# A change to a kernel

A Trainium2 kernel in Tile for eight cores. Each change is traced through the code before it is run; then its result is given, and at the end why.

## The inputs

From the reference program:

~~~python
kernel_name = 'mk_xattn_ffn_d1_seqx_r4_24dd10'
~~~

The reference program's inputs, by name, type and shape, before any split over the cores:

~~~text
x: bfloat16 [4, 512, 512]
ctx_512: bfloat16 [4, 512, 128]
L0_ffn_gate_w: bfloat16 [8, 512]
L0_ffn_w1: bfloat16 [8, 512, 352]
L0_ffn_w2: bfloat16 [8, 352, 512]
L0_ffn_w3: bfloat16 [8, 512, 352]
L0_ffn_sw1: bfloat16 [512, 352]
L0_ffn_sw2: bfloat16 [352, 512]
L0_ffn_sw3: bfloat16 [512, 352]
~~~

## The kernel

This version passes the check below.

~~~python
import concourse.bass as bass
import concourse.tile as tile
from concourse import mybir
from concourse.libnrt import PhysicalAddress, get_dma_mask_from_physical, logical_to_physical_core_id
BF = mybir.dt.bfloat16
F32 = mybir.dt.float32
I32 = mybir.dt.int32
U32 = mybir.dt.uint32
ACT = mybir.ActivationFunctionType
OP = mybir.AluOpType
PE, ACTE, DVE, POOL, SP = (mybir.EngineType.PE, mybir.EngineType.Activation, mybir.EngineType.DVE,
                           mybir.EngineType.Pool, mybir.EngineType.SP)
NB = 2
NG = 8
D = 16
E = 512
T = 512
H = 352
HP = 384
NE = 8
CAP = 64
NOV = 3
def input_shard_spec():
    return {
        "x": (("core_a", "core_b"), "hbm", None),
        "ctx_512": (("core_a", "core_b"), None, None),
    }
def kernel(tc: tile.TileContext, ins: dict, outs: list) -> None:
    nc = tc.nc
    x, ctx = ins["x"], ins["ctx_512"]
    gate_w = ins["L0_ffn_gate_w"]
    w1, w3, w2 = ins["L0_ffn_w1"], ins["L0_ffn_w3"], ins["L0_ffn_w2"]
    sw1, sw3, sw2 = ins["L0_ffn_sw1"], ins["L0_ffn_sw3"], ins["L0_ffn_sw2"]
    out = outs[0]
    with (
        tc.sbuf_pool(name="const", bufs=1) as cp,
        tc.sbuf_pool(name="work", bufs=2) as wp,
        tc.sbuf_pool(name="pexp", bufs=3) as pp,
        tc.psum_pool(name="ps_s", bufs=2) as ps_s,
        tc.psum_pool(name="ps_m", bufs=1) as ps_m,
        tc.psum_pool(name="ps_h", bufs=2) as ps_h,
    ):
        x_sb = cp.tile([128, NB, E], BF, name="x_sb")
        c_sb = cp.tile([128, 4, 128], BF, name="c_sb")
        g_sb = cp.tile([8, E], BF, name="g_sb")
        xr = x[0].rearrange("(b p) e -> b p e", p=128)
        nc.sync.dma_start(out=x_sb[:, 0, :], in_=xr[0])
        nc.scalar.dma_start(out=c_sb[:], in_=ctx[0].rearrange("(c p) e -> p c e", p=128))
        nc.sync.dma_start(out=x_sb[:, 1, :], in_=xr[1])
        nc.sync.dma_start(out=g_sb[:], in_=gate_w[:, :])
        w1s = cp.tile([128, 4, (NE + 1) * HP], BF, name="w1s")
        w3s = cp.tile([128, 4, (NE + 1) * HP], BF, name="w3s")
        w2s = cp.tile([128, NE + 1, 3, E], BF, name="w2s")
        for e in (NE, *range(NE)):
            a1, a3, a2 = (sw1, sw3, sw2) if e == NE else (w1[e], w3[e], w2[e])
            nc.sync.dma_start(out=w1s[:, :, e * HP:e * HP + H], in_=a1.rearrange("(p c) h -> p c h", c=4))
            nc.sync.dma_start(out=w3s[:, :, e * HP:e * HP + H], in_=a3.rearrange("(p c) h -> p c h", c=4))
            nc.sync.dma_start(out=w2s[:, e, 0:2, :], in_=a2[0:256].rearrange("(c p) d -> p c d", p=128))
            nc.sync.dma_start(out=w2s[0:96, e, 2, :], in_=a2[256:352])
        ones = cp.tile([128, 128], BF, name="ones")
        nc.gpsimd.memset(ones[:], 1.0)
        ident = cp.tile([128, 128], BF, name="ident")
        nc.gpsimd.affine_select(out=ident[:], in_=ones[:], compare_op=OP.is_equal, fill=0.0,
                                base=0, pattern=[[-1, 128]], channel_multiplier=1)
        kx = cp.tile([128, 4, NG, 32], BF, name="kx")
        nc.gpsimd.memset(kx[:, :, :, 16:32], 0.0)
        nc.gpsimd.memset(kx[:, :, :, 16:17], 1.0)
        nc.vector.tensor_copy(kx[:, :, :, 0:16], c_sb[:].rearrange("p c (g d) -> p c g d", d=16))
        xq = cp.tile([128, NB, 2, 4, 4, 32], BF, name="xq")
        for G in range(2):
            nc.gpsimd.memset(xq[:, 0, G, :, :, 16:32], 0.0)
        def late_constants():
            for G in range(2):
                nc.gpsimd.memset(xq[:, 1, G, :, :, 16:32], 0.0)
            nc.gpsimd.iota(iota8[:], pattern=[[1, 8]], base=0, channel_multiplier=0,
                           allow_small_or_imprecise_dtypes=True)
            nc.gpsimd.iota(slots[:], pattern=[[1, CAP]], base=1, channel_multiplier=0,
                           allow_small_or_imprecise_dtypes=True)
            nc.gpsimd.affine_select(out=tri[:], in_=ones[:], compare_op=OP.is_ge, fill=0.0,
                                    base=0, pattern=[[1, 128]], channel_multiplier=-1)
            nc.gpsimd.memset(ovp[:], 0.0)
            for w in (w1s, w3s):
                nc.gpsimd.memset(w[:].rearrange("p c (e h) -> p c e h", h=HP)[:, :, :, H:HP], 0.0)
        iota8 = cp.tile([128, 8], F32, name="iota8")
        slots = cp.tile([128, CAP], BF, name="slots")
        tri = cp.tile([128, 128], BF, name="tri")
        ovp = cp.tile([128, NB, 4, 16], F32, name="ovp")
        def rstd_of(var, tag):
            v = wp.tile([128, 1], F32, tag=tag + "v")
            vh = wp.tile([128, 1], F32, tag=tag + "vh")
            yi = wp.tile([128, 1], I32, tag=tag + "yi")
            a = wp.tile([128, 1], F32, tag=tag + "a")
            ys = [wp.tile([128, 1], F32, tag=tag + f"y{i}", name=f"{tag}y{i}") for i in range(3)]
            nc.vector.tensor_scalar(v[:], var, 1e-5, None, OP.add)
            nc.vector.tensor_scalar(yi[:], v[:].bitcast(I32), 1, None, OP.arith_shift_right)
            nc.vector.tensor_scalar(vh[:], v[:], 0.5, None, OP.mult)
            nc.vector.tensor_scalar(ys[0][:].bitcast(I32), yi[:], -1.0, float(0x5F3759DF), OP.mult, OP.add)
            y = ys[0]
            for i in (1, 2):
                nc.vector.tensor_scalar(a[:], y[:], y[:], vh[:], OP.mult, OP.mult)
                nc.vector.tensor_scalar(ys[i][:], a[:], 1.5, y[:], OP.subtract, OP.mult)
                y = ys[i]
            return y
        def layernorm(src, dsts, tag):
            st = wp.tile([128, 6], F32, tag=tag + "st")
            mv = wp.tile([128, 2], F32, tag=tag + "mv")
            nc.vector.bn_stats(st[:], src)
            nc.vector.bn_aggr(mv[:], st[:])
            r = rstd_of(mv[:, 1:2], tag)
            for dst, part in dsts:
                nc.vector.tensor_scalar(dst, part, mv[:, 0:1], r[:], OP.subtract, OP.mult)
        kT = cp.tile([128, 2, T], BF, name="kT")
        qT = cp.tile([128, NB, 2, 4, 128], BF, name="qT")
        def k_transposes():
            for G in range(2):
                tp = ps_h.tile([128, T], BF, tag="h", name="tpk")
                for c in range(4):
                    nc.tensor.transpose(tp[:, c * 128:(c + 1) * 128], kx[:, c, G * 4:G * 4 + 4, :], ident[:])
                nc.scalar.copy(kT[:, G], tp[:])
        def q_norm(b):
            xv = x_sb[:, b, :].rearrange("p (G r i d) -> p G i r d", G=2, r=4, i=4)
            layernorm(x_sb[:, b, :], [(xq[:, b, G, :, :, 0:16], xv[:, G]) for G in range(2)], "n")
        def q_transposes(b, split):
            for G in range(2):
                tp = ps_h.tile([128, 4, 128], BF, tag="h", name="tpq")
                for i in range(4):
                    nc.tensor.transpose(tp[:, i, :], xq[:, b, G, i].rearrange("p r d -> p (r d)"), ident[:])
                (nc.scalar.copy if split and G else nc.vector.tensor_copy)(qT[:, b, G], tp[:])
        K2_LIMIT = 182.0
        ALL_SAFE = 0x45800000
        flag = cp.tile([1, 1], F32, name="flag")
        safe = []
        def guard_flag():
            sq = wp.tile([128, 32, 16], F32, tag="sq", bufs=1)
            mt = wp.tile([128, 32], F32, tag="mt", bufs=1)
            fl = wp.tile([128, 32], BF, tag="fl", bufs=1)
            cv = c_sb[:].rearrange("p c (g d) -> p (c g) d", d=16)
            nc.gpsimd.tensor_tensor(sq[:], cv, cv, OP.mult)
            w = 8
            while w > 1:
                nc.gpsimd.tensor_tensor(sq[:, :, 0:w], sq[:, :, 0:w], sq[:, :, w:2 * w], OP.add)
                w //= 2
            nc.gpsimd.tensor_tensor(mt[:], sq[:, :, 0], sq[:, :, 1], OP.add)
            nc.gpsimd.tensor_scalar(fl[:], mt[:], K2_LIMIT, None, OP.is_le)
            yield
            fp = ps_h.tile([1, 32], F32, tag="h", name="fp")
            nc.tensor.matmul(fp[:], lhsT=ones[:, 0:1], rhs=fl[:], start=True, stop=True)
            nc.vector.tensor_reduce(flag[:], fp[:], axis=mybir.AxisListType.X, op=OP.add)
            safe.append(nc.values_load(flag[0:1, 0:1].bitcast(I32), engines=[PE, DVE], min_val=0, max_val=ALL_SAFE,
                                       skip_runtime_bounds_check_because="it counts among 128 * 32"))
        def guard(b):
            with tc.If(safe[0] < ALL_SAFE):
                mx = wp.tile([128, 2, 4, 4], F32, tag="mx", bufs=1)
                for half in range(2):
                    for i in range(4):
                        for p in range(2):
                            s_ps = ps_s.tile([128, 2, T], F32, tag="s", name="g_ps")
                            for rr in range(2):
                                r0 = 32 * (2 * p + rr)
                                nc.tensor.matmul(s_ps[:, rr, :], lhsT=qT[r0:r0 + 32, b, half, i, :],
                                                 rhs=kT[r0:r0 + 32, half, :], start=True, stop=True)
                            nc.vector.tensor_reduce(mx[:, half, i, 2 * p:2 * p + 2], s_ps[:],
                                                    axis=mybir.AxisListType.X, op=OP.max)
                nc.vector.tensor_scalar(xq[:, b, :, :, :, 16], mx[:], -1.0, None, OP.mult)
                q_transposes(b, False)
        y1 = cp.tile([128, NB, E], F32, name="y1")
        tiles = [(b, half, i, p) for b in range(NB) for half in range(2) for i in range(4) for p in range(2)]
        s_of, p_of, o_of = {}, {}, {}
        def qk(j):
            b, half, i, p = tiles[j]
            s_of[j] = s_ps = ps_s.tile([128, 2, 4, 128], F32, tag="s", name="s_ps")
            for c in range(4):
                for rr in range(2):
                    r0 = 32 * (2 * p + rr)
                    nc.tensor.matmul(s_ps[:, rr, c, :],
                                     lhsT=kT[r0:r0 + 32, half, c * 128:(c + 1) * 128],
                                     rhs=qT[r0:r0 + 32, b, half, i, :],
                                     start=True, stop=True)
        def expo(j):
            p_of[j] = pe = pp.tile([128, 2, 4, 128], BF, tag="p", name="pe")
            nc.scalar.activation(pe[:], s_of.pop(j)[:], ACT.Exp, scale=0.25)
        def pv(j):
            b, half, i, p = tiles[j]
            if (i, p) == (0, 0):
                o_of[0] = ps_m.tile([128, 512], F32, tag="o", name="o_ps")
            o_ps, pe = o_of[0][:, 0:272].rearrange("p (h d) -> p h d", d=17), p_of.pop(j)
            for rr in range(2):
                for c in range(4):
                    nc.tensor.matmul(o_ps[:, (2 * p + rr) * 4 + i, :], lhsT=pe[:, rr, c, :],
                                     rhs=kx[:, c, half * 4 + 2 * p + rr, 0:17], start=(c == 0), stop=(c == 3))
            if (i, p) == (3, 1):
                r = wp.tile([128, 16], F32, tag="r")
                at = wp.tile([128, 16, D], F32, tag="at")
                nc.vector.reciprocal(r[:], o_ps[:, :, 16])
                nc.vector.tensor_tensor(at[:], o_ps[:, :, 0:16], r[:].unsqueeze(2).to_broadcast([128, 16, D]), OP.mult)
                sl = slice(half * 256, half * 256 + 256)
                nc.vector.tensor_tensor(y1[:, b, sl], at[:].rearrange("p h d -> p (h d)"), x_sb[:, b, sl], OP.add)
        gT = cp.tile([128, 4, 8], BF, name="gT")
        def gate_setup():
            tp = ps_h.tile([128, 4, 8], BF, tag="h", name="tpg")
            gr = g_sb[:].rearrange("e (p c) -> e c p", c=4)
            for c in range(4):
                nc.tensor.transpose(tp[:, c, :], gr[:, c, :], ident[0:8, 0:8])
            nc.vector.tensor_copy(gT[:], tp[:])
        ob = cp.tile([128, NB, E], BF, name="ob")
        def block(b):
            n_alloc = [0, 0]
            def bank(shape, dt, name):
                n_alloc[0] += 1
                if b and n_alloc[0] % 2:
                    big = ps_s.tile([128, 2, 4, 128], F32, tag="s", name=name)
                    flat = big[:, 0].rearrange("p c q -> p (c q)")
                    if dt == BF:
                        flat = flat.bitcast(BF)
                else:
                    flat = ps_h.tile([128, 512 if dt == F32 else 1024], dt, tag="h", name=name)[:]
                n = 1
                for s in shape:
                    n *= s
                flat = flat[:, 0:n]
                if len(shape) == 2:
                    return flat.rearrange("p (a b) -> p a b", b=shape[1])
                if len(shape) == 3:
                    return flat.rearrange("p (a b c) -> p a b c", b=shape[1], c=shape[2])
                return flat
            def ybank(name):
                n_alloc[1] += 1
                return ps_m.tile([128, E], F32, tag="o" if b and n_alloc[1] % 2 else "y", name=name)
            evac = nc.scalar.copy if b else nc.vector.tensor_copy
            xn2 = wp.tile([128, E], BF, tag="xn2")
            layernorm(y1[:, b, :], [(xn2[:], y1[:, b, :])], "m")
            xs2 = xn2[:].rearrange("p (d c) -> p c d", c=4)
            yield
            yield
            yield
            x2T = wp.tile([128, 4, 128], BF, tag="x2T")
            tp = bank([4, 128], BF, "tpx")
            for c in range(4):
                nc.tensor.transpose(tp[:, c, :], xs2[:, c, :], ident[:])
            evac(x2T[:], tp)
            yield
            lg = bank([8], F32, "lg")
            for c in range(4):
                nc.tensor.matmul(lg, lhsT=x2T[:, c, :], rhs=gT[:, c, :], start=(c == 0), stop=(c == 3))
            th = wp.tile([128, 8], F32, tag="th")
            s = wp.tile([128, 8], F32, tag="sg")
            m8 = wp.tile([128, 8], F32, tag="m8")
            i8 = wp.tile([128, 8], U32, tag="i8")
            idf = wp.tile([128, 2], F32, tag="idf")
            den = wp.tile([128, 1], F32, tag="den")
            rc = wp.tile([128, 1], F32, tag="rc")
            wk = wp.tile([128, 2], F32, tag="wk")
            e2 = wp.tile([128, 8], F32, tag="e2")
            em = wp.tile([128, 8], BF, tag="em")
            c1 = wp.tile([128, 8], F32, tag="c1")
            cw = wp.tile([128, 8], F32, tag="cw")
            nc.scalar.activation(th[:], lg, ACT.Tanh, scale=0.5)
            nc.vector.tensor_scalar(s[:], th[:], 0.5, 0.5, OP.mult, OP.add)
            nc.vector.max(m8[:], s[:])
            nc.vector.max_index(i8[:], m8[:], s[:])
            nc.vector.tensor_copy(idf[:], i8[:, 0:2])
            nc.vector.tensor_scalar(e2[:], iota8[:], idf[:, 1:2], None, OP.is_equal)
            nc.vector.scalar_tensor_tensor(em[:], iota8[:], idf[:, 0:1], e2[:], OP.is_equal, OP.add)
            nc.vector.tensor_scalar(den[:], m8[:, 0:1], m8[:, 1:2], 1e-20, OP.add, OP.add)
            nc.vector.reciprocal(rc[:], den[:])
            nc.vector.tensor_scalar(wk[:], m8[:, 0:2], rc[:], 1.25, OP.mult, OP.mult)
            nc.vector.tensor_scalar(c1[:], e2[:], wk[:, 1:2], None, OP.mult)
            nc.vector.tensor_scalar(cw[:], iota8[:], idf[:, 0:1], wk[:, 0:1], OP.is_equal, OP.mult)
            nc.gpsimd.tensor_tensor(cw[:], cw[:], c1[:], OP.add)
            hps = {}
            def up(key, w, rhs, e, chunks=range(3)):
                hp = bank([2, len(chunks), w], F32, "hp")
                for i, ws in enumerate((w1s, w3s)):
                    for k, hc in enumerate(chunks):
                        for c in range(4):
                            col = bass.ds(e * HP + hc * 128, 128) if not isinstance(e, int) else \
                                slice(e * HP + hc * 128, e * HP + hc * 128 + 128)
                            nc.tensor.matmul(hp[:, i, k, :], lhsT=ws[:, c, col], rhs=rhs(c),
                                             start=(c == 0), stop=(c == 3))
                hps[key] = hp
            def act(key):
                hp = hps.pop(key)
                n, w = hp.shape[2], hp.shape[3]
                t = wp.tile([128, 3, CAP], F32, tag="t", bufs=3, name="t")
                m1 = wp.tile([128, 3, CAP], F32, tag="m1", bufs=3, name="m1")
                a = wp.tile([128, 3, CAP], BF, tag="a", bufs=6, name="a")
                t, m1, a = [v[:].rearrange("p k w -> p (k w)")[:, 0:n * w].rearrange("p (k w) -> p k w", w=w)
                            for v in (t, m1, a)]
                nc.scalar.activation(t, hp[:, 0], ACT.Tanh, scale=0.5)
                nc.vector.scalar_tensor_tensor(m1, t, 1.0, hp[:, 0], OP.add, OP.mult)
                nc.vector.tensor_tensor(a, m1, hp[:, 1], OP.mult)
                return a
            sh = []
            up("s0", 128, lambda c: x2T[:, c, :], NE, [0])
            yield
            sh.append(act("s0"))
            up("s1", 128, lambda c: x2T[:, c, :], NE, [1])
            yield
            pc = bank([2, 8], F32, "pc")
            nc.tensor.matmul(pc[:, 0, :], lhsT=tri[:], rhs=em[:], start=True, stop=True)
            nc.tensor.matmul(pc[:, 1, :], lhsT=ones[:], rhs=em[:], start=True, stop=True)
            q1 = wp.tile([128, 8], BF, tag="q1")
            cnt = wp.tile([128, 8], F32, tag="cnt")
            P = wp.tile([128, NE, CAP], BF, tag="P")
            Pw = wp.tile([128, NE, CAP], BF, tag="Pw")
            nc.vector.tensor_tensor(q1[:], pc[:, 0, :], em[:], OP.mult)
            for hf in range(2):
                sl = slice(4 * hf, 4 * hf + 4)
                nc.vector.tensor_tensor(P[:, sl], q1[:, sl].unsqueeze(2).to_broadcast([128, 4, CAP]),
                                        slots[:].unsqueeze(1).to_broadcast([128, 4, CAP]), OP.is_equal)
            nc.vector.tensor_copy(cnt[:], pc[:, 1, :])
            nc.gpsimd.tensor_tensor(Pw[:], P[:], cw[:].unsqueeze(2).to_broadcast([128, NE, CAP]), OP.mult)
            sh.append(act("s1"))
            up("s2", 128, lambda c: x2T[:, c, :], NE, [2])
            yield
            ov = ovp[:, b]
            acc = wp.tile([128, 3 * NOV + 1, 8], F32, tag="acc")
            q2 = wp.tile([128, 8], F32, tag="q2")
            oi = wp.tile([1, 4], I32, tag="oi")
            nc.gpsimd.tensor_scalar(acc[:, 3 * NOV], cnt[:], float(CAP), None, OP.is_gt)
            nc.gpsimd.tensor_copy(ov[:, 0, 9:16], acc[:, 3 * NOV, 0:7])
            for k, d in enumerate((1, 2, 4)):
                nc.gpsimd.tensor_tensor(ov[:, k + 1, 8:16], ov[:, k, 8:16], ov[:, k, 8 - d:16 - d], OP.add)
            nc.gpsimd.tensor_scalar(q2[:], q1[:], float(CAP), None, OP.subtract)
            for k in range(NOV):
                sel = wp.tile([128, 8], F32, tag=f"sel{k}")
                nc.gpsimd.tensor_scalar(sel[:], ov[:, 3, 8:16], float(k), None, OP.is_equal)
                nc.gpsimd.tensor_tensor(sel[:], sel[:], acc[:, 3 * NOV], OP.mult)
                nc.gpsimd.tensor_tensor(acc[:, k], sel[:], q2[:], OP.mult)
                nc.gpsimd.tensor_tensor(acc[:, NOV + k], sel[:], cw[:], OP.mult)
                nc.gpsimd.tensor_tensor(acc[:, 2 * NOV + k], sel[:], iota8[:], OP.mult)
            for w in (4, 2, 1):
                nc.gpsimd.tensor_tensor(acc[:, :, 0:w], acc[:, :, 0:w], acc[:, :, w:2 * w], OP.add)
            nc.gpsimd.tensor_copy(oi[:], acc[0:1, 2 * NOV:3 * NOV + 1, 0])
            def gather(p):
                gp = bank([4, 128], F32, "gp")
                for c in range(4):
                    nc.tensor.matmul(gp[:, c, :], lhsT=xs2[:, c, :],
                                     rhs=P[:, 2 * p:2 * p + 2, :].rearrange("p e j -> p (e j)"),
                                     start=True, stop=True)
                xp = wp.tile([128, 4, 2, CAP], BF, tag="xp", bufs=3, name="xp")
                evac(xp[:].rearrange("p c e j -> p c (e j)"), gp)
                return xp
            ysh = ybank("ysh")
            def sdown(k):
                rows = 96 if k == 2 else 128
                nc.tensor.matmul(ysh[:], lhsT=sh[k][0:rows, 0, :], rhs=w2s[0:rows, NE, k, :],
                                 start=(k == 0), stop=(k == 2))
            xps = {0: gather(0)}
            sdown(0)
            sdown(1)
            yield
            sh.append(act("s2"))
            xps[1] = gather(1)
            yield
            y2 = wp.tile([128, E], F32, tag="y2")
            acts, ysb = {}, {}
            wT = wp.tile([128, 4, 128], BF, tag="wT")
            def down(p):
                ys = ybank("ys")
                for hc in range(3):
                    rows = 96 if hc == 2 else 128
                    for k in range(2):
                        nc.tensor.matmul(ys[64 * k:64 * k + 64, :], lhsT=acts[2 * p + k][0:rows, hc, :],
                                         rhs=w2s[0:rows, 2 * p + k, hc, :], start=(hc == 0), stop=(hc == 2))
                ysb[p] = o = wp.tile([128, E], BF, tag="ysb", bufs=4, name="ysb")
                evac(o[:], ys[:])
            def wtrans():
                tw = bank([4, 128], BF, "tw")
                for p in range(4):
                    nc.tensor.transpose(tw[:, p, :], Pw[:, 2 * p:2 * p + 2, :].rearrange("p e j -> p (e j)"), ident[:])
                evac(wT[:], tw)
            for p in range(4):
                up(2 * p, CAP, lambda c: xps[p][:, c, 0, :], 2 * p)
                if p == 0:
                    sdown(2)
                    nc.vector.scalar_tensor_tensor(y2[:], ysh[:], 0.5, y1[:, b, :], OP.mult, OP.add)
                yield
                acts[2 * p] = act(2 * p)
                if 1 <= p < 3:
                    xps[p + 1] = gather(p + 1)
                up(2 * p + 1, CAP, lambda c: xps[p][:, c, 1, :], 2 * p + 1)
                if p == 1:
                    wtrans()
                if p:
                    down(p - 1)
                yield
                acts[2 * p + 1] = act(2 * p + 1)
            yield
            down(3)
            vals = nc.values_load_multi_w_load_instructions(
                oi[0:1, 0:4], engines=[PE, ACTE, DVE], min_val=0, max_val=7,
                skip_runtime_bounds_check_because="sums of an expert index or of at most three ones")[1]
            yield
            for k in range(NOV):
                with tc.If(vals[3] > k):
                    sk, ck = acc[:, k, 0:1], acc[:, NOV + k, 0:1]
                    Pk = wp.tile([128, CAP], BF, tag="Pk", name="Pk")
                    Pwk = wp.tile([128, CAP], BF, tag="Pwk", name="Pwk")
                    nc.vector.tensor_scalar(Pk[:], slots[:], sk, None, OP.is_equal)
                    nc.vector.tensor_scalar(Pwk[:], slots[:], sk, ck, OP.is_equal, OP.mult)
                    gp = bank([4, CAP], F32, "gpk")
                    for c in range(4):
                        nc.tensor.matmul(gp[:, c, :], lhsT=xs2[:, c, :], rhs=Pk[:], start=True, stop=True)
                    xk = wp.tile([128, 4, CAP], BF, tag="xk", name="xk")
                    nc.vector.tensor_copy(xk[:], gp)
                    tw = bank([128], BF, "twk")
                    nc.tensor.transpose(tw[0:CAP], Pwk[:], ident[:])
                    wk_T = wp.tile([CAP, 128], BF, tag="wkT", name="wkT")
                    nc.scalar.copy(wk_T[:], tw[0:CAP])
                    up("o", CAP, lambda c: xk[:, c, :], vals[k])
                    a = act("o")
                    ys = ybank("ysk")
                    for hc in range(3):
                        rows = 96 if hc == 2 else 128
                        nc.tensor.matmul(ys[0:CAP, :], lhsT=a[0:rows, hc, :],
                                         rhs=w2s[0:rows, bass.ds(vals[k], 1), hc, :].rearrange("p o d -> p (o d)"),
                                         start=(hc == 0), stop=(hc == 2))
                    yk = wp.tile([CAP, E], BF, tag="yk", name="yk")
                    nc.scalar.copy(yk[:], ys[0:CAP, :])
                    yo = ybank("yo")
                    nc.tensor.matmul(yo[:], lhsT=wk_T[:], rhs=yk[:], start=True, stop=True)
                    nc.vector.tensor_add(y2[:], yo[:], y2[:])
            yf = ybank("yf")
            for p in range(4):
                nc.tensor.matmul(yf[:], lhsT=wT[:, p, :], rhs=ysb[p][:], start=(p == 0), stop=(p == 3))
            nc.vector.tensor_add(ob[:, b, :], yf[:], y2[:])
        every = cp.tile([128, 7, NB, E], BF, name="every")
        of = out[:, :, :].flatten_outer_dims().rearrange("(r b p) e -> b p r e", b=NB, p=128)
        def route_to_zero(arm):
            first = arm.logical - arm.logical % 8
            phys = [logical_to_physical_core_id(first + r, arm.node_id_4, trn_type="TRN2") for r in range(8)]
            return arm.logical % 8, [get_dma_mask_from_physical(p, phys[0]) for p in phys], phys[0]
        def send(cc, b):
            for arm in tc.SwitchCoreId([POOL, SP], n=512):
                rank, masks, zero = route_to_zero(arm)
                if rank:
                    pa = PhysicalAddress.from_phys(zero)
                    cc.remote_dma(every[:, rank - 1, b, :], ob[:, b, :], remote_sem=cc.sems[b],
                                  pid=pa.pnc, routing_id=pa.rid, dma_engine_mask=masks[rank])
                else:
                    nc.sync.dma_start(out=of[b, :, 0], in_=ob[:, b, :])
                    cc.wait_inc(cc.sems[b], sum(bin(m).count("1") for m in masks[1:]), acquire=[every[:, :, b, :]])
                    nc.sync.dma_start(out=of[b, :, 1:8], in_=every[:, :, b, :])
        def run(gen, n=10 ** 6):
            for _ in range(n):
                if next(gen, 0) == 0:
                    return
        with (
            tc.manual_schedule(engines={PE, ACTE, DVE}),
            tc.collective(replica_groups=[list(range(8))], shared_outs=[every[:]], sems=NB) as cc,
        ):
            warm = wp.tile([128, 1], F32, tag="warm", bufs=1)
            nc.scalar.activation(warm[:], ones[:, 0:1], ACT.Exp)
            gf = guard_flag()
            run(gf, 1)
            late_constants()
            k_transposes()
            q_norm(0)
            q_transposes(0, True)
            run(gf)
            guard(0)
            g0, g1 = block(0), block(1)
            fill = {j: (lambda: run(g0, 1)) for j in range(17, 32)}
            fill[1] = lambda: q_norm(1)
            fill[5] = lambda: q_transposes(1, False)
            fill[6] = gate_setup
            fill[10] = lambda: guard(1)
            qk(0)
            for j in range(32):
                expo(j)
                if j + 1 < 32:
                    qk(j + 1)
                if j:
                    pv(j - 1)
                if j in fill:
                    fill[j]()
            pv(31)
            for _ in range(5):
                run(g1, 1)
                run(g0, 1)
            run(g0)
            cc.wait_entry_barrier(synchronizes=[every[:]])
            send(cc, 0)
            run(g1)
            send(cc, 1)
~~~

## The check

Each version is built for the chip and then run in the instruction-level simulator with its race detector on. The run must end, and the outputs must be finite and agree with the reference within bounds. A version can fail by a data race, a semaphore race, a deadlock, NaN or inf, wrong values, a read of memory that it has not written, or a refusal by the build. The simulator fills memory that was never written with NaN and refuses most reads of bytes that still belong to an earlier tile. Tile gives a tile its slot at its first write; tiles of one tag take their slots in the order in which the code first writes them, while other ready work may be reordered; a deadlock over slots is found when the kernel is built.

## Change 1, to the kernel above

~~~diff
--- before.py
+++ after.py
@@ -20,6 +20,7 @@
 NE = 8
 CAP = 64
 NOV = 3
+BITS_OF_CAP = 0x42800000
 def input_shard_spec():
     return {
         "x": (("core_a", "core_b"), "hbm", None),
@@ -59,13 +60,14 @@
             nc.sync.dma_start(out=w2s[0:96, e, 2, :], in_=a2[256:352])
         ones = cp.tile([128, 128], BF, name="ones")
         nc.gpsimd.memset(ones[:], 1.0)
+        mhalf = cp.tile([128, 1], F32, name="mhalf")
+        nc.gpsimd.memset(mhalf[:], -0.5)
         ident = cp.tile([128, 128], BF, name="ident")
         nc.gpsimd.affine_select(out=ident[:], in_=ones[:], compare_op=OP.is_equal, fill=0.0,
                                 base=0, pattern=[[-1, 128]], channel_multiplier=1)
         kx = cp.tile([128, 4, NG, 32], BF, name="kx")
         nc.gpsimd.memset(kx[:, :, :, 16:32], 0.0)
         nc.gpsimd.memset(kx[:, :, :, 16:17], 1.0)
-        nc.vector.tensor_copy(kx[:, :, :, 0:16], c_sb[:].rearrange("p c (g d) -> p c g d", d=16))
         xq = cp.tile([128, NB, 2, 4, 4, 32], BF, name="xq")
         for G in range(2):
             nc.gpsimd.memset(xq[:, 0, G, :, :, 16:32], 0.0)
@@ -78,37 +80,30 @@
                            allow_small_or_imprecise_dtypes=True)
             nc.gpsimd.affine_select(out=tri[:], in_=ones[:], compare_op=OP.is_ge, fill=0.0,
                                     base=0, pattern=[[1, 128]], channel_multiplier=-1)
-            nc.gpsimd.memset(ovp[:], 0.0)
+            nc.gpsimd.iota(slots2[:], pattern=[[1, CAP]], base=CAP + 1, channel_multiplier=0,
+                           allow_small_or_imprecise_dtypes=True)
             for w in (w1s, w3s):
                 nc.gpsimd.memset(w[:].rearrange("p c (e h) -> p c e h", h=HP)[:, :, :, H:HP], 0.0)
+            for w in (*w1o, *w3o):
+                nc.gpsimd.memset(w[:, :, H:HP], 0.0)
         iota8 = cp.tile([128, 8], F32, name="iota8")
         slots = cp.tile([128, CAP], BF, name="slots")
         tri = cp.tile([128, 128], BF, name="tri")
-        ovp = cp.tile([128, NB, 4, 16], F32, name="ovp")
-        def rstd_of(var, tag):
-            v = wp.tile([128, 1], F32, tag=tag + "v")
-            vh = wp.tile([128, 1], F32, tag=tag + "vh")
-            yi = wp.tile([128, 1], I32, tag=tag + "yi")
-            a = wp.tile([128, 1], F32, tag=tag + "a")
-            ys = [wp.tile([128, 1], F32, tag=tag + f"y{i}", name=f"{tag}y{i}") for i in range(3)]
-            nc.vector.tensor_scalar(v[:], var, 1e-5, None, OP.add)
-            nc.vector.tensor_scalar(yi[:], v[:].bitcast(I32), 1, None, OP.arith_shift_right)
-            nc.vector.tensor_scalar(vh[:], v[:], 0.5, None, OP.mult)
-            nc.vector.tensor_scalar(ys[0][:].bitcast(I32), yi[:], -1.0, float(0x5F3759DF), OP.mult, OP.add)
-            y = ys[0]
-            for i in (1, 2):
-                nc.vector.tensor_scalar(a[:], y[:], y[:], vh[:], OP.mult, OP.mult)
-                nc.vector.tensor_scalar(ys[i][:], a[:], 1.5, y[:], OP.subtract, OP.mult)
-                y = ys[i]
-            return y
-        def layernorm(src, dsts, tag):
+        slots2 = cp.tile([128, CAP], BF, name="slots2")
+        w1o, w3o = [[cp.tile([128, 4, HP], BF, name=f"w{i}o{b}") for b in range(NB)] for i in (1, 3)]
+        w2o = [cp.tile([128, 3, E], BF, name=f"w2o{b}") for b in range(NB)]
+        def ln_stats(src, tag):
             st = wp.tile([128, 6], F32, tag=tag + "st")
             mv = wp.tile([128, 2], F32, tag=tag + "mv")
+            r = wp.tile([128, 1], F32, tag=tag + "r")
             nc.vector.bn_stats(st[:], src)
             nc.vector.bn_aggr(mv[:], st[:])
-            r = rstd_of(mv[:, 1:2], tag)
-            for dst, part in dsts:
-                nc.vector.tensor_scalar(dst, part, mv[:, 0:1], r[:], OP.subtract, OP.mult)
+            v = wp.tile([128, 1], F32, tag=tag + "v")
+            nc.vector.tensor_scalar(v[:], mv[:, 1:2], 1e-5, None, OP.add)
+            nc.gpsimd.tensor_tensor(r[:], v[:], mhalf[:], OP.pow)
+            return mv[:, 0:1], r[:]
+        def ln_apply(stats, dst, src):
+            nc.vector.tensor_scalar(dst, src, stats[0], stats[1], OP.subtract, OP.mult)
         kT = cp.tile([128, 2, T], BF, name="kT")
         qT = cp.tile([128, NB, 2, 4, 128], BF, name="qT")
         def k_transposes():
@@ -117,9 +112,11 @@
                 for c in range(4):
                     nc.tensor.transpose(tp[:, c * 128:(c + 1) * 128], kx[:, c, G * 4:G * 4 + 4, :], ident[:])
                 nc.scalar.copy(kT[:, G], tp[:])
+        q_stats = {}
         def q_norm(b):
             xv = x_sb[:, b, :].rearrange("p (G r i d) -> p G i r d", G=2, r=4, i=4)
-            layernorm(x_sb[:, b, :], [(xq[:, b, G, :, :, 0:16], xv[:, G]) for G in range(2)], "n")
+            for G in range(2):
+                ln_apply(q_stats[b], xq[:, b, G, :, :, 0:16], xv[:, G])
         def q_transposes(b, split):
             for G in range(2):
                 tp = ps_h.tile([128, 4, 128], BF, tag="h", name="tpq")
@@ -134,14 +131,9 @@
             sq = wp.tile([128, 32, 16], F32, tag="sq", bufs=1)
             mt = wp.tile([128, 32], F32, tag="mt", bufs=1)
             fl = wp.tile([128, 32], BF, tag="fl", bufs=1)
-            cv = c_sb[:].rearrange("p c (g d) -> p (c g) d", d=16)
-            nc.gpsimd.tensor_tensor(sq[:], cv, cv, OP.mult)
-            w = 8
-            while w > 1:
-                nc.gpsimd.tensor_tensor(sq[:, :, 0:w], sq[:, :, 0:w], sq[:, :, w:2 * w], OP.add)
-                w //= 2
-            nc.gpsimd.tensor_tensor(mt[:], sq[:, :, 0], sq[:, :, 1], OP.add)
-            nc.gpsimd.tensor_scalar(fl[:], mt[:], K2_LIMIT, None, OP.is_le)
+            nc.scalar.activation(sq[:], c_sb[:].rearrange("p c (g d) -> p (c g) d", d=16), ACT.Square)
+            nc.vector.tensor_reduce(mt[:], sq[:], axis=mybir.AxisListType.X, op=OP.add)
+            nc.vector.tensor_scalar(fl[:], mt[:], K2_LIMIT, None, OP.is_le)
             yield
             fp = ps_h.tile([1, 32], F32, tag="h", name="fp")
             nc.tensor.matmul(fp[:], lhsT=ones[:, 0:1], rhs=fl[:], start=True, stop=True)
@@ -228,10 +220,10 @@
                 return ps_m.tile([128, E], F32, tag="o" if b and n_alloc[1] % 2 else "y", name=name)
             evac = nc.scalar.copy if b else nc.vector.tensor_copy
             xn2 = wp.tile([128, E], BF, tag="xn2")
-            layernorm(y1[:, b, :], [(xn2[:], y1[:, b, :])], "m")
+            stats = ln_stats(y1[:, b, :], "m")
+            yield
+            ln_apply(stats, xn2[:], y1[:, b, :])
             xs2 = xn2[:].rearrange("p (d c) -> p c d", c=4)
-            yield
-            yield
             yield
             x2T = wp.tile([128, 4, 128], BF, tag="x2T")
             tp = bank([4, 128], BF, "tpx")
@@ -268,9 +260,9 @@
             nc.vector.tensor_scalar(cw[:], iota8[:], idf[:, 0:1], wk[:, 0:1], OP.is_equal, OP.mult)
             nc.gpsimd.tensor_tensor(cw[:], cw[:], c1[:], OP.add)
             hps = {}
-            def up(key, w, rhs, e, chunks=range(3)):
+            def up(key, w, rhs, e, chunks=range(3), weights=(w1s, w3s)):
                 hp = bank([2, len(chunks), w], F32, "hp")
-                for i, ws in enumerate((w1s, w3s)):
+                for i, ws in enumerate(weights):
                     for k, hc in enumerate(chunks):
                         for c in range(4):
                             col = bass.ds(e * HP + hc * 128, 128) if not isinstance(e, int) else \
@@ -290,48 +282,53 @@
                 nc.vector.scalar_tensor_tensor(m1, t, 1.0, hp[:, 0], OP.add, OP.mult)
                 nc.vector.tensor_tensor(a, m1, hp[:, 1], OP.mult)
                 return a
-            sh = []
-            up("s0", 128, lambda c: x2T[:, c, :], NE, [0])
-            yield
-            sh.append(act("s0"))
-            up("s1", 128, lambda c: x2T[:, c, :], NE, [1])
             yield
             pc = bank([2, 8], F32, "pc")
             nc.tensor.matmul(pc[:, 0, :], lhsT=tri[:], rhs=em[:], start=True, stop=True)
             nc.tensor.matmul(pc[:, 1, :], lhsT=ones[:], rhs=em[:], start=True, stop=True)
             q1 = wp.tile([128, 8], BF, tag="q1")
-            cnt = wp.tile([128, 8], F32, tag="cnt")
-            P = wp.tile([128, NE, CAP], BF, tag="P")
-            Pw = wp.tile([128, NE, CAP], BF, tag="Pw")
+            m8c = wp.tile([128, 8], F32, tag="m8c")
+            i8c = wp.tile([128, 8], U32, tag="i8c")
+            icf = wp.tile([128, NOV], F32, tag="icf")
+            P = wp.tile([128, NE + 1, CAP], BF, tag="P")
+            Pw = wp.tile([128, NE + 1, CAP], BF, tag="Pw")
             nc.vector.tensor_tensor(q1[:], pc[:, 0, :], em[:], OP.mult)
+            nc.vector.max(m8c[:], pc[:, 1, :])
+            nc.vector.max_index(i8c[:], m8c[:], pc[:, 1, :])
             for hf in range(2):
                 sl = slice(4 * hf, 4 * hf + 4)
                 nc.vector.tensor_tensor(P[:, sl], q1[:, sl].unsqueeze(2).to_broadcast([128, 4, CAP]),
                                         slots[:].unsqueeze(1).to_broadcast([128, 4, CAP]), OP.is_equal)
-            nc.vector.tensor_copy(cnt[:], pc[:, 1, :])
-            nc.gpsimd.tensor_tensor(Pw[:], P[:], cw[:].unsqueeze(2).to_broadcast([128, NE, CAP]), OP.mult)
+            first = nc.values_load(i8c[0:1, 0:1].bitcast(I32), engines=[SP], min_val=0, max_val=NE - 1,
+                                   skip_runtime_bounds_check_because="max_index returns an index below 8")
+            for wo, w in ((w1o[b], w1), (w3o[b], w3)):
+                nc.sync.dma_start(out=wo[:, :, 0:H], in_=w[bass.ds(first, 1)].rearrange("o (p c) h -> p (o c) h", c=4))
+            nc.sync.dma_start(out=w2o[b][:, 0:2, :],
+                              in_=w2[bass.ds(first, 1), 0:256].rearrange("o (c p) d -> p (o c) d", p=128))
+            nc.sync.dma_start(out=w2o[b][0:96, 2, :], in_=w2[bass.ds(first, 1), 256:352].rearrange("o p d -> (o p) d"))
+            nc.gpsimd.tensor_tensor(Pw[:, 0:NE], P[:, 0:NE], cw[:].unsqueeze(2).to_broadcast([128, NE, CAP]), OP.mult)
+            yield
+            sh = []
+            up("s0", 128, lambda c: x2T[:, c, :], NE, [0])
+            yield
+            sh.append(act("s0"))
+            up("s1", 128, lambda c: x2T[:, c, :], NE, [1])
+            yield
             sh.append(act("s1"))
             up("s2", 128, lambda c: x2T[:, c, :], NE, [2])
             yield
-            ov = ovp[:, b]
-            acc = wp.tile([128, 3 * NOV + 1, 8], F32, tag="acc")
-            q2 = wp.tile([128, 8], F32, tag="q2")
-            oi = wp.tile([1, 4], I32, tag="oi")
-            nc.gpsimd.tensor_scalar(acc[:, 3 * NOV], cnt[:], float(CAP), None, OP.is_gt)
-            nc.gpsimd.tensor_copy(ov[:, 0, 9:16], acc[:, 3 * NOV, 0:7])
-            for k, d in enumerate((1, 2, 4)):
-                nc.gpsimd.tensor_tensor(ov[:, k + 1, 8:16], ov[:, k, 8:16], ov[:, k, 8 - d:16 - d], OP.add)
-            nc.gpsimd.tensor_scalar(q2[:], q1[:], float(CAP), None, OP.subtract)
-            for k in range(NOV):
-                sel = wp.tile([128, 8], F32, tag=f"sel{k}")
-                nc.gpsimd.tensor_scalar(sel[:], ov[:, 3, 8:16], float(k), None, OP.is_equal)
-                nc.gpsimd.tensor_tensor(sel[:], sel[:], acc[:, 3 * NOV], OP.mult)
-                nc.gpsimd.tensor_tensor(acc[:, k], sel[:], q2[:], OP.mult)
-                nc.gpsimd.tensor_tensor(acc[:, NOV + k], sel[:], cw[:], OP.mult)
-                nc.gpsimd.tensor_tensor(acc[:, 2 * NOV + k], sel[:], iota8[:], OP.mult)
-            for w in (4, 2, 1):
-                nc.gpsimd.tensor_tensor(acc[:, :, 0:w], acc[:, :, 0:w], acc[:, :, w:2 * w], OP.add)
-            nc.gpsimd.tensor_copy(oi[:], acc[0:1, 2 * NOV:3 * NOV + 1, 0])
+            nc.vector.tensor_copy(icf[:], i8c[:, 0:NOV])
+            j8 = wp.tile([128, 8], F32, tag="j8")
+            sk = wp.tile([128, NOV], F32, tag="sk")
+            ck = wp.tile([128, NOV], F32, tag="ck")
+            def overflow_slots(k):
+                Pk, Pwk = (P[:, NE, :], Pw[:, NE, :])
+                nc.vector.scalar_tensor_tensor(j8[:], iota8[:], icf[:, k:k + 1], q1[:], OP.is_equal, OP.mult,
+                                               accum_out=sk[:, k:k + 1])
+                nc.vector.scalar_tensor_tensor(j8[:], iota8[:], icf[:, k:k + 1], cw[:], OP.is_equal, OP.mult,
+                                               accum_out=ck[:, k:k + 1])
+                nc.vector.tensor_scalar(Pk, slots2[:], sk[:, k:k + 1], None, OP.is_equal)
+                nc.vector.tensor_scalar(Pwk, slots2[:], sk[:, k:k + 1], ck[:, k:k + 1], OP.is_equal, OP.mult)
             def gather(p):
                 gp = bank([4, 128], F32, "gp")
                 for c in range(4):
@@ -386,44 +383,64 @@
                     down(p - 1)
                 yield
                 acts[2 * p + 1] = act(2 * p + 1)
-            yield
+                if p == 2:
+                    overflow_slots(0)
+            gp = bank([4, CAP], F32, "gpo")
+            for c in range(4):
+                nc.tensor.matmul(gp[:, c, :], lhsT=xs2[:, c, :], rhs=P[:, NE, :], start=True, stop=True)
+            xo = wp.tile([128, 4, CAP], BF, tag="xo")
+            evac(xo[:], gp)
+            tw = bank([128], BF, "two")
+            nc.tensor.transpose(tw[0:CAP], Pw[:, NE, :], ident[:])
+            wTo = wp.tile([CAP, 128], BF, tag="wTo")
+            evac(wTo[:], tw[0:CAP])
             down(3)
-            vals = nc.values_load_multi_w_load_instructions(
-                oi[0:1, 0:4], engines=[PE, ACTE, DVE], min_val=0, max_val=7,
-                skip_runtime_bounds_check_because="sums of an expert index or of at most three ones")[1]
-            yield
-            for k in range(NOV):
-                with tc.If(vals[3] > k):
-                    sk, ck = acc[:, k, 0:1], acc[:, NOV + k, 0:1]
-                    Pk = wp.tile([128, CAP], BF, tag="Pk", name="Pk")
-                    Pwk = wp.tile([128, CAP], BF, tag="Pwk", name="Pwk")
-                    nc.vector.tensor_scalar(Pk[:], slots[:], sk, None, OP.is_equal)
-                    nc.vector.tensor_scalar(Pwk[:], slots[:], sk, ck, OP.is_equal, OP.mult)
+            yield
+            up("o", CAP, lambda c: xo[:, c, :], 0, weights=(w1o[b], w3o[b]))
+            yield
+            ao = act("o")
+            conds = nc.values_load_multi_w_load_instructions(
+                m8c[0:1, 1:NOV].bitcast(I32), engines=[PE, ACTE, DVE], min_val=0, max_val=0x43000000,
+                skip_runtime_bounds_check_because="the bits of a float count of at most 128")[1]
+            yf = ybank("yf")
+            for p in range(4):
+                nc.tensor.matmul(yf[:], lhsT=wT[:, p, :], rhs=ysb[p][:], start=(p == 0), stop=False)
+            yield
+            ys = ybank("yso") if b else bank([E], F32, "yso")
+            for hc in range(3):
+                rows = 96 if hc == 2 else 128
+                nc.tensor.matmul(ys[0:CAP, :], lhsT=ao[0:rows, hc, :], rhs=w2o[b][0:rows, hc, :],
+                                 start=(hc == 0), stop=(hc == 2))
+            yo = wp.tile([CAP, E], BF, tag="yo")
+            evac(yo[:], ys[0:CAP, :])
+            nc.tensor.matmul(yf[:], lhsT=wTo[:], rhs=yo[:], start=False, stop=True)
+            for k in range(1, NOV):
+                with tc.If(conds[k - 1] > BITS_OF_CAP):
+                    ek = nc.values_load(i8c[0:1, k:k + 1].bitcast(I32), engines=[PE], min_val=0, max_val=NE - 1,
+                                        skip_runtime_bounds_check_because="max_index returns an index below 8")
+                    overflow_slots(k)
                     gp = bank([4, CAP], F32, "gpk")
                     for c in range(4):
-                        nc.tensor.matmul(gp[:, c, :], lhsT=xs2[:, c, :], rhs=Pk[:], start=True, stop=True)
-                    xk = wp.tile([128, 4, CAP], BF, tag="xk", name="xk")
+                        nc.tensor.matmul(gp[:, c, :], lhsT=xs2[:, c, :], rhs=P[:, NE, :], start=True, stop=True)
+                    xk = wp.tile([128, 4, CAP], BF, tag="xo", name="xk")
                     nc.vector.tensor_copy(xk[:], gp)
                     tw = bank([128], BF, "twk")
-                    nc.tensor.transpose(tw[0:CAP], Pwk[:], ident[:])
-                    wk_T = wp.tile([CAP, 128], BF, tag="wkT", name="wkT")
-                    nc.scalar.copy(wk_T[:], tw[0:CAP])
-                    up("o", CAP, lambda c: xk[:, c, :], vals[k])
+                    nc.tensor.transpose(tw[0:CAP], Pw[:, NE, :], ident[:])
+                    wTk = wp.tile([CAP, 128], BF, tag="wTo", name="wTk")
+                    nc.scalar.copy(wTk[:], tw[0:CAP])
+                    up("o", CAP, lambda c: xk[:, c, :], ek)
                     a = act("o")
-                    ys = ybank("ysk")
+                    ys = ybank("ysk") if b else bank([E], F32, "ysk")
                     for hc in range(3):
                         rows = 96 if hc == 2 else 128
                         nc.tensor.matmul(ys[0:CAP, :], lhsT=a[0:rows, hc, :],
-                                         rhs=w2s[0:rows, bass.ds(vals[k], 1), hc, :].rearrange("p o d -> p (o d)"),
+                                         rhs=w2s[0:rows, bass.ds(ek, 1), hc, :].rearrange("p o d -> p (o d)"),
                                          start=(hc == 0), stop=(hc == 2))
-                    yk = wp.tile([CAP, E], BF, tag="yk", name="yk")
+                    yk = wp.tile([CAP, E], BF, tag="yo", name="yk")
                     nc.scalar.copy(yk[:], ys[0:CAP, :])
-                    yo = ybank("yo")
-                    nc.tensor.matmul(yo[:], lhsT=wk_T[:], rhs=yk[:], start=True, stop=True)
-                    nc.vector.tensor_add(y2[:], yo[:], y2[:])
-            yf = ybank("yf")
-            for p in range(4):
-                nc.tensor.matmul(yf[:], lhsT=wT[:, p, :], rhs=ysb[p][:], start=(p == 0), stop=(p == 3))
+                    yx = bank([E], F32, "yx")
+                    nc.tensor.matmul(yx, lhsT=wTk[:], rhs=yk[:], start=True, stop=True)
+                    nc.vector.tensor_add(y2[:], yx, y2[:])
             nc.vector.tensor_add(ob[:, b, :], yf[:], y2[:])
         every = cp.tile([128, 7, NB, E], BF, name="every")
         of = out[:, :, :].flatten_outer_dims().rearrange("(r b p) e -> b p r e", b=NB, p=128)
@@ -452,17 +469,22 @@
         ):
             warm = wp.tile([128, 1], F32, tag="warm", bufs=1)
             nc.scalar.activation(warm[:], ones[:, 0:1], ACT.Exp)
+            q_stats[0] = ln_stats(x_sb[:, 0, :], "n")
+            nc.vector.tensor_copy(kx[:, :, :, 0:16], c_sb[:].rearrange("p c (g d) -> p c g d", d=16))
             gf = guard_flag()
             run(gf, 1)
+            q_norm(0)
             late_constants()
             k_transposes()
-            q_norm(0)
             q_transposes(0, True)
             run(gf)
             guard(0)
             g0, g1 = block(0), block(1)
-            fill = {j: (lambda: run(g0, 1)) for j in range(17, 32)}
-            fill[1] = lambda: q_norm(1)
+            fill = {j: (lambda: run(g0, 1)) for j in (16, 17, 18, 20, 21, 23, 24, 26, 27, 29, 31)}
+            def q1_stats():
+                q_stats[1] = ln_stats(x_sb[:, 1, :], "n")
+            fill[1] = q1_stats
+            fill[2] = lambda: q_norm(1)
             fill[5] = lambda: q_transposes(1, False)
             fill[6] = gate_setup
             fill[10] = lambda: guard(1)
@@ -476,10 +498,9 @@
                 if j in fill:
                     fill[j]()
             pv(31)
-            for _ in range(5):
-                run(g1, 1)
+            for n in range(30):
+                run(g1, 1 if n < 5 else 0)
                 run(g0, 1)
-            run(g0)
             cc.wait_entry_barrier(synchronizes=[every[:]])
             send(cc, 0)
             run(g1)
~~~

### Trace

1. Hunks, in the diff's order.
   - Constants: `BITS_OF_CAP`; `mhalf` [128,1] F32 filled by a Pool memset. The `kx` copy moves from setup into the scheduled part.
   - `late_constants`: the `ovp` memset goes. `slots2` iota and zero columns H:HP of `w1o`/`w3o` arrive.
   - Layernorm is split into `ln_stats` (Pool `pow` gives r) and `ln_apply`. `q_norm` reads `q_stats[b]`.
   - `guard_flag`: Square on ScalarE, reduce and compare on VectorE.
   - `block`: yields move. `up` gains `weights`. Counts go through `max`/`max_index` into `m8c`/`i8c`. An SP register drives DMAs into `w1o`, `w3o`, `w2o`. P and Pw grow to NE+1.
   - `overflow_slots(k)` replaces the Pool sums.
   - Tail: one unconditional overflow pass (`gpo`, `two`, `up("o")`, `yso`), `yf` opened earlier, and Ifs for k=1,2 using `ysk` and `yx`.
   - Driver: new fill trips, and a 30-trip interleaving of g0 and g1.

2. Is each new name written before it is read?
   - `mhalf` is memset at setup, before any `pow`.
   - `kx[..., 0:16]` is copied before `k_transposes()`. Columns 16:32 still come from the setup memsets.
   - `q_stats[0]` is set before `q_norm(0)`. `q_stats[1]` is set by `fill[1]`, and `fill[2]` uses it.
   - `slots2` and the `w1o` padding are written by `late_constants()`, before any block runs. The weight DMA writes columns 0:H, so the two are disjoint.
   - `w2o[b][0:96, 2, :]` is loaded and the matmul reads `0:rows` with rows=96, so the unwritten rows 96..127 are untouched.
   - `P[:, NE]` is written by `overflow_slots(0)` at p=2, before the `gpo` matmuls. All of these close.

3. Are the new operands legal?
   - `max` and `max_index` read `pc` in PSUM on VectorE. The second takes `m8c` from SBUF and one tensor from PSUM, within the Trainium skill's PSUM page limit of one PSUM tensor input per VectorE instruction.
   - Pool `pow` uses SBUF only.
   - Count bits: the maximum of 128 is 0x43000000, matching `max_val`. 64.0 is 0x42800000, matching `BITS_OF_CAP`, and positive floats order as their bits.
   - New constant space is 6 tiles of 3072 B, or 18432 B. The main weights take 82944 B, so the total stays far from the roughly 208 KiB usable.

4. Does g0 start too early? `fill[16]` runs the first segment, `ln_stats(y1[:, 0, :])`. At j=16 `pv(15)` is written before the fill. Tile 15 is b=0, half=1, i=3, p=1, which writes the last half of `y1[:, 0]`. This closes.

5. How do the generators interleave? The segments are: 1 stats, 2 apply, 3 x2T, 4 gate, 5 pc, 6 s0, 7 s1, 8 s2, 9 gather(0), 10 gather(1), 11 up(0), 12 to 18 the other ups, 19 `gpo`, 20 `up("o")`, 21 `yf`, 22 the rest.
   - Eleven fill trips take g0 through 11. Loop trips n=0..4 then run g1 segments 1..5 beside g0 segments 12..16, and n=5..10 finish g0.
   - `run(g1, 0)` iterates nothing, so g1 stays at 5.

6. Can tag "h" (two slots) jam there? At n=3, g1's `lg` is its bank call 2, even, so it takes "h". g0's `up(3)` holds one slot and `tw` has been evacuated, so a slot is free. g1's `pc` is call 3, taking "s", and is read within its segment. g0's tail: `gpo` and `two` are each evacuated at once, and hp "o" is freed by `act("o")`. Then `yso`, `gpk`, `twk`, hp, `ysk` and `yx` are consumed in turn. No jam on "h".

7. Can tags "o" and "y" of `ps_m` (bufs=1 each) jam for b=0? `ybank` always gives "y". `ysh` is freed by the y2 operation in segment 11. `ys` of p=0..3 are each evacuated. `yf` then takes "y" and holds it. The code routes `yso` and `ysk` around it: `ybank("yso") if b else bank([E], F32, "yso")`. This closes for b=0.

8. The same for b=1, where `tag="o" if b and n_alloc[1] % 2 else "y"`. Counting calls:
   - `ysh` 1, "o".
   - `down(0)` 2, "y".
   - `down(1)` 3, "o".
   - `down(2)` 4, "y".
   - `down(3)` 5, "o".
   - `yf` 6, "y".
   - `yso` 7, "o", and `down(3)`'s tile has been evacuated by then.
   - First trip of `for k in range(1, NOV)`: `ys = ybank("ysk") if b` is call 8, "y".
   - Second trip: call 9, "o".

9. Is `yf` released before call 8? `yf` is opened by `start=(p == 0)`, closed by `nc.tensor.matmul(yf[:], lhsT=wTo[:], rhs=yo[:], start=False, stop=True)`, and read by `nc.vector.tensor_add(ob[:, b, :], yf[:], y2[:])`, which stands after the loop over k. That read is an accessor, so the slot of "y" is held until it is done.

   The `ysk` matmul of k=1 is the first write of a tile in the same single slot, and it stands before that read. PE and DVE are both under `manual_schedule(engines={PE, ACTE, DVE})`, so the final add cannot move ahead. It also depends on y2, which the If body updates with `nc.vector.tensor_add(y2[:], yx, y2[:])`, and `yx` needs `yk`, which needs `ysk`.

   So `ysk` needs the slot of `yf`, `yf` needs the final add, and the final add needs `ysk`. The cycle is closed.

10. Does the If let it escape when no second expert overflows? The Python loop traces the body whatever the data, and slots are assigned at build. The earlier version's tail opened `yf` only after the Ifs, so no such hold existed there; its calls alternated with each tile consumed before the next of its tag.

11. Remaining places.
   - `yf`'s accumulation is interrupted by the `yso` matmuls, but those lie in another bank, so its `has_written` bits survive.
   - `overflow_slots(1)` rewrites `P[:, NE]` after the `gpo` reads, an ordinary tracked dependency.
   - `sk`/`ck` accumulators are read by the next VectorE instructions through tiles, so Tile adds the waits.
   - The SP register load follows `max_index` through `i8c`.

12. Weighing: the value path, operands and data ordering close. The slot cycle on tag "y" in block 1 does not close and is certain on every schedule, since engine order and data dependence both fix it. It should be met while the kernel is being built, before any value is computed. The forecast is a deadlock between `ysk` of k=1 and the live `yf`.

Verdict before the run: it deadlocks (chance of passing: 4 in 100).

### Result

The version deadlocked.

~~~text
concourse.bass_interp.DeadlockException: Deadlock detected!
Tile ysk_2899 (needed by I-2849, BassTileConditionalBlock from kernel.py::418) is waiting for a slot of tag 'y' of pool 'ps_m' (bufs=1); all of that tag's slots are held by yf_2837.
If the tiles on a line above must be live at the same time, raise bufs= for their tag or give some of them another tag.
Core 0, ins I-2908, BassTileConditionalBlock from kernel.py::418 deadlocked waiting for instruction I-2854, InstTensorScalarPtr from kernel.py::328 to complete in instruction I-2908
Core 0, ins I-2908, BassTileConditionalBlock from kernel.py::418 deadlocked waiting for instruction I-2861, InstMatmult from kernel.py::424 to complete in instruction I-2908
Core 0, ins I-2908, BassTileConditionalBlock from kernel.py::418 deadlocked waiting for instruction I-2855, InstTensorScalarPtr from kernel.py::330 to complete in instruction I-2908
Core 0, ins I-2908, BassTileConditionalBlock from kernel.py::418 deadlocked waiting for instruction I-2856, InstTensorScalarPtr from kernel.py::331 to complete in instruction I-2908
Core 0, ins I-2908, BassTileConditionalBlock from kernel.py::418 deadlocked waiting for instruction I-2907, InstTensorTensor from kernel.py::443 to complete in instruction I-2908
Core 0, ins I-2908, BassTileConditionalBlock from kernel.py::418 deadlocked waiting for instruction I-2858, InstMatmult from kernel.py::424 to complete in instruction I-2908
Core 0, ins I-2908, BassTileConditionalBlock from kernel.py::418 deadlocked waiting for instruction I-2865, InstMatmult from kernel.py::428 to complete in instruction I-2908
Core 
~~~

## Trying a fix

Step 9 found this fault. The message's `ysk_2899` is the k=1 `ysk`, call 8 of `ybank`. It waits for tag 'y' of `ps_m` (bufs=1), held by `yf_2837` until the add after both Ifs. `ysk` needs another tag; `bank` already serves b=0.

~~~diff
--- before.py
+++ after.py
@@ -431,5 +431,5 @@
                     up("o", CAP, lambda c: xk[:, c, :], ek)
                     a = act("o")
-                    ys = ybank("ysk") if b else bank([E], F32, "ysk")
+                    ys = bank([E], F32, "ysk")
                     for hc in range(3):
                         rows = 96 if hc == 2 else 128
~~~

With `ysk` from `bank`, nothing after `yf` asks for 'y'; `yso` keeps 'o'. In block 1 the If's five `bank` tiles alternate between 's' and 'h', two slots each, every tile consumed before its slot is needed again, and no PSUM is added. The moved parity of `yx` and the k=2 calls is harmless. The main risk is a fault the deadlock hid: the register-indexed loads, the `accum_out` sums or the early-opened `yf`. A pass is likelier. Chance of passing: 82 in 100.

The patched version passed the check.

The run confirms that moving `ysk` off tag 'y' removes the deadlock and that the outputs agree with the reference; the patched version was not run on a chip. It does not show that either If body was entered. The patch cures the fault for the check: the wait on `yf` is gone and no ordering is added. It gives up no part of the change, and the printed lines show no second place, since `yso` takes "o".

## Why change 1 failed

With one slot, a new tile cannot be first written until the last reader of the held tile is done; if that reader depends on the new tile, or is held behind its write by the fixed order, neither can go ahead. The rule rests on the code and the builder's message. The original kernel allocated `yf` only after all its Ifs, so `yf` was not held across them.

On a chip. The build stops while the instructions are being ordered, so no program exists and nothing reaches a chip.

The trace in hindsight. Steps 8 and 9 decided it and hold when recounted. Step 10 also recounts: the original gave `yf` call 12 in block 1, after six calls in the Ifs. The segments of step 5 recount to 22, with g0 ending at n=10.

The patched version bears out step 6's "No jam on "h"" and step 7 for block 0, within this check. The space claim in step 3, "far from the roughly 208 KiB usable", rested on a partial sum: 18432 B for the six weight tiles and 82944 B are right, but the remaining tiles were not added, and "New constant space is 6 tiles" leaves out the small new constants `slots2` and `mhalf`. Step 12 named no second fault, and the run of the patched version showed none.

To carry over. When a tile's allocation is moved earlier while its last read stays behind, as here across a conditional block, count the allocations of its tag up to that read, parity included, and check that none of them needs the held slot.
